# A change to a kernel

A Trainium2 kernel in Tile. Each change is traced through the code before it is run; then its result is given, and at the end why.

## The inputs

The reference program's inputs, by name, type and shape:

~~~text
x: float32 [3125, 256]
src: int32 [50000]
dst: int32 [50000]
edge_attr_2: float32 [50000, 2]
L0_gnn_W_forward: float32 [64, 256]
L0_gnn_W_reverse: float32 [64, 256]
L0_gnn_attn_forward: float32 [1, 4, 64]
L0_mix_Wq: float32 [4, 256, 256]
L0_mix_Wk: float32 [4, 256, 256]
L0_mix_Wv: float32 [4, 256, 256]
L0_mix_Wo: float32 [4, 256, 256]
L0_mix_bo: float32 [4, 256]
L0_mix_ln1_g: float32 [4, 256]
L0_mix_ln1_b: float32 [4, 256]
L0_mix_W1: float32 [4, 256, 1024]
L0_mix_b1: float32 [4, 1024]
L0_mix_W2: float32 [4, 1024, 256]
L0_mix_b2: float32 [4, 256]
L0_mix_ln2_g: float32 [4, 256]
L0_mix_ln2_b: float32 [4, 256]
L0_ffn_gate_w: float32 [256, 8]
L0_ffn_gate_b: float32 [8]
L0_ffn_W1: float32 [8, 256, 512]
L0_ffn_b1: float32 [8, 512]
L0_ffn_W2: float32 [8, 512, 256]
L0_ffn_b2: float32 [8, 256]
L1_gnn_weight: float32 [512, 256]
L1_gnn_bias: float32 [256]
L1_mix_w_qkv: float32 [256, 768]
L1_mix_b_qkv: float32 [768]
L1_mix_kln_g: float32 [32]
L1_mix_kln_b: float32 [32]
L1_mix_vln_g: float32 [32]
L1_mix_vln_b: float32 [32]
L1_mix_w1: float32 [256, 256]
L1_mix_b1: float32 [256]
L1_mix_w2: float32 [256, 256]
L1_mix_b2: float32 [256]
L1_ffn_Wr: float32 [256, 8]
L1_ffn_br: float32 [8]
L1_ffn_W1: float32 [8, 256, 256]
L1_ffn_b1: float32 [8, 256]
L1_ffn_g1: float32 [8, 256]
L1_ffn_be1: float32 [8, 256]
L1_ffn_m1: float32 [8, 256]
L1_ffn_v1: float32 [8, 256]
L1_ffn_W2: float32 [8, 256, 256]
L1_ffn_b2: float32 [8, 256]
L1_ffn_g2: float32 [8, 256]
L1_ffn_be2: float32 [8, 256]
L1_ffn_m2: float32 [8, 256]
L1_ffn_v2: float32 [8, 256]
L1_ffn_Wo: float32 [8, 256, 256]
L1_ffn_bo: float32 [8, 256]
~~~

## The kernel

This version passes the check below. Parts that the changes do not touch are left out, as marked.

~~~python
from contextlib import ExitStack, contextmanager
import concourse.bass as bass
import concourse.tile as tile
from concourse import mybir
from concourse.masks import make_identity
from concourse._compat import with_exitstack
F32 = mybir.dt.float32
I32 = mybir.dt.int32
AF = mybir.ActivationFunctionType
ALU = mybir.AluOpType
AX = mybir.AxisListType
N, E, D = 3125, 50000, 256
P = 125
NT = N // P
ET = E // P
KC = D // 128
# ... lines 17 to 21 left out
NH = 8
DH = D // NH
# ... lines 24 to 46 left out
def bc(ap, axis, n):
    a = ap.unsqueeze(axis)
    shape = list(a.shape)
    shape[axis] = n
    return a.to_broadcast(shape)
Q = 128
LAST = N - (NT - 1) * Q
NPAD = NT * Q
QB = 108
NS = 4 * QB
CH = 16
NCH = NS // CH
C4 = 260
RB, RE = 400, E // 400
SEG = E // 4 + 1
ME = 256
# ... lines 63 to 75 left out
def _windows():
# ... lines 77 to 85 left out
        return next((t for t in range(N) if mean[t] - dev[t] >= k), N - 1)
    wins, a = [], 0
    for b in range(1, QB + 1):
        wide = False
        if b < QB:
            x, y = node(a * Q), min(float(N), node((b + 1) * Q))
            edges = E * ((y / N) ** 0.5 - (x / N) ** 0.5)
# ... lines 93 to 116 left out
    X = pre.tile([Q, NT, D], F32, name="X", tag="X")
# ... lines 118 to 137 left out
def fast_path(ctx: ExitStack, tc: tile.TileContext, i, out, ident, flag, X):
    nc = tc.nc
    const = ctx.enter_context(tc.tile_pool(name="fconst", bufs=1))
    psum = ctx.enter_context(tc.tile_pool(name="fpsum", bufs=1, space=bass.MemoryType.PSUM))
    dram = ctx.enter_context(tc.tile_pool(name="fdram", bufs=1, space=bass.MemoryType.DRAM))
    stat = ctx.enter_context(tc.tile_pool(name="fstat", bufs=3))
    def ps(kind, shape):
        return psum.tile(shape, F32, name=kind, tag=kind, bufs=2)
    iota = const.tile([Q, Q], F32, name="iota", tag="iota")
    nc.gpsimd.iota(iota, pattern=[[1, Q]], base=0, channel_multiplier=0, allow_small_or_imprecise_dtypes=True)
    ones = const.tile([Q, Q], F32, name="ones", tag="ones")
# ... lines 149 to 152 left out
    nc.gpsimd.affine_select(out=earlier, in_=earlier, compare_op=ALU.is_gt, fill=0.0, base=0,
                            pattern=[[1, Q]], channel_multiplier=-1)
# ... lines 155 to 158 left out
    nc.gpsimd.affine_select(out=below, in_=below, compare_op=ALU.is_gt, fill=0.0, base=0,
                            pattern=[[1, NE], [-1, NE]], channel_multiplier=0)
# ... lines 161 to 170 left out
    def col(name, k):
        a = _COLS[name][0] + k
        return cols[:, a:a + 1]
# ... lines 174 to 182 left out
    def rows(t):
        return LAST if t == NT - 1 else Q
# ... lines 185 to 199 left out
        pt = ps("tr", [Q, KC, Q])
# ... lines 201 to 210 left out
    def one_hot(pool, b, n, tag="oh", bufs=2):
        oh = pool.tile([Q, 4, Q], F32, name="oh", tag=tag, bufs=bufs)
# ... lines 213 to 225 left out
    def softmax_of(pool, lg):
        n = lg.shape[1]
        m = pool.tile([Q, n], F32, name="sm_m", tag="sm_m", bufs=2)
        nc.vector.tensor_reduce(m, lg, AX.X, ALU.max)
# ... lines 230 to 232 left out
        nc.vector.tensor_reduce(s, lg, AX.X, ALU.add)
# ... lines 234 to 237 left out
        pt = ps("tr", [NE, n, Q])
# ... lines 239 to 244 left out
            py = ps("acc", [Q, D])
            nc.tensor.matmul(py, cT[:, j, :], bt, start=True, stop=True)
            nc.vector.tensor_tensor(X[:, t0 + j, :], py, X[:, t0 + j, :], ALU.add)
    def add_expert(py, cw, t):
        r = rows(t)
        nc.vector.scalar_tensor_tensor(X[0:r, t, :], py, cw, X[0:r, t, :], op0=ALU.mult, op1=ALU.add)
    slot = const.tile([Q, 2, NT], I32, name="slot", tag="slot")
    gate = const.tile([Q, 2, NT], F32, name="gate", tag="gate")
    used = const.tile([Q, NE], F32, name="used", tag="used")
    nc.gpsimd.iota(used, pattern=[[ST, NE]], base=0, channel_multiplier=0, allow_small_or_imprecise_dtypes=True)
    first = const.tile([Q, NE], F32, name="first", tag="first")
    nc.gpsimd.iota(first, pattern=[[ST, NE]], base=0, channel_multiplier=0, allow_small_or_imprecise_dtypes=True)
# ... lines 257 to 259 left out
    Mall = const.tile([Q, NCH, 4], F32, name="Mall", tag="Mall")
# ... lines 261 to 263 left out
    with ExitStack() as l0:
        wp = l0.enter_context(tc.tile_pool(name="w0", bufs=1))
        g0 = l0.enter_context(tc.tile_pool(name="g0", bufs=1))
        rowQ = g0.tile([Q, QB], I32, name="rowQ", tag="rowQ")
        cnt = g0.tile([Q, QB], F32, name="cnt", tag="cnt")
        mv1, rs1, mv2, rs2 = (g0.tile([Q, NT] + ([2] if k % 2 == 0 else []), F32, name=f"ln{k}", tag=f"ln{k}")
                              for k in range(4))
        nc.vector.memset(mv1, 0.0)
        table = dram.tile([NPAD, 136], F32, name="table", tag="table")
        SEGM = 12 * SEG
        etab = dram.tile([4 * SEGM], F32, name="etab", tag="etab")
        marks = dram.tile([QB * Q + NPAD, 4], F32, name="marks", tag="marks")
        zero = g0.tile([Q, D], F32, name="zero", tag="zero")
# ... lines 277 to 289 stand in the diff
            for c in range(c0, c1):
                held[c] = (e3, srcI, nil, c0 * CH)
        def sort_edges(c0, c1):
            a, z = c0 * CH // 4, c1 * CH // 4
            n, h = z - a, slice(4 * a, 4 * z)
# ... lines 295 to 301 stand in the diff
            nc.vector.scalar_tensor_tensor(own, e3[:, :, 0], -float(NPAD), own, op0=ALU.add, op1=ALU.mult)
            nc.vector.tensor_scalar(src1[:, h], own, float(NPAD), None, op0=ALU.add)
        def quads_of_edges():
            def tmp(name, shape, dt=F32, tag="", p=Q):
                many = {"gt": 3, "acc0": 4, "oh": 2, "vs": 2}.get(tag, 1)
                return g0.tile([p] + shape, dt, name=name, tag=tag, bufs=many)
# ... lines 308 to 329 stand in the diff
            ef = et.rearrange("p j f -> p (j f)")
# ... lines 331 to 345 stand in the diff
            nc.vector.tensor_tensor(up, dF[:, 1:W + 1], dF[:, 0:W], ALU.is_ge)
# ... lines 347 to 352 stand in the diff
                nc.gpsimd.memset(lim[:, 1, q:q + 1], float(z - 1 if z < RB else z))
            low = tmp("low", [NT - 1, SW], tag="oh")
            nc.gpsimd.memset(low, 0.0)
            low0 = tmp("low0", [SEEK[0][1]], tag="acc0")
            nb = tmp("nb", [NT], tag="h3")
            for q, (a, z) in enumerate(SEEK):
                nc.vector.tensor_scalar(low[:, q - 1, 0:z - a] if q else low0, bB[:, a:z], nid[:, q:q + 1], None,
                                        op0=ALU.is_lt)
            nc.vector.tensor_reduce(nb[:, 1:NT], low, AX.X, ALU.add)
            nc.vector.tensor_reduce(nb[:, 0:1], low0, AX.X, ALU.add)
# ... lines 363 to 368 left out
            nc.vector.tensor_reduce(oks[:, 0:1], good, AX.X, ALU.min)
            nc.vector.tensor_scalar(nb, nb, -1.0, 0.0, op0=ALU.add, op1=ALU.max)
            nbI = tmp("nbI", [NT], I32, tag="h5")
            nc.vector.tensor_copy(nbI, nb)
            drow = i["dst"].rearrange("(b j) -> b j", j=RE)
            got = []
            for k, (a, z) in enumerate(((0, 13), (13, 19), (19, NT))):
# ... lines 376 to 389 stand in the diff
            nc.gpsimd.tensor_copy(shift[:, 0:Q - 1], ident[:, 1:Q])
            last = tmp("last", [Q], tag="acc0", p=1)
            nc.gpsimd.memset(last, 0.0)
            nc.gpsimd.memset(last[:, Q - 1:Q], 1.0)
            pn = ps("seg", [Q, NT])
            nc.tensor.matmul(pn, shift, EC[:, 0:NT], start=True, stop=False)
            nc.tensor.matmul(pn, last, EC[0:1, 1:NT + 1], start=False, stop=True)
            mk = tmp("mk", [NT, 4], tag="h7")
            nc.vector.tensor_copy(mk[:, :, 0], nid)
            nc.vector.tensor_copy(mk[:, :, 1], EC[:, 0:NT])
            nc.vector.tensor_copy(mk[:, :, 3], pn)
            deg = tmp("deg", [NT], tag="h2")
            nc.vector.tensor_tensor(deg, mk[:, :, 3], EC[:, 0:NT], ALU.subtract)
# ... lines 403 to 405 left out
            nqI = tmp("nqI", [NT], I32, tag="h5")
            nc.vector.tensor_copy(nqI, deg)
            nc.vector.tensor_scalar(nqI, nqI, 2, None, op0=ALU.logical_shift_right)
            nq = tmp("nq", [NT], tag="h8")
            nc.vector.tensor_copy(nq, nqI)
            pq = ps("seg", [Q, 2, NT])
            nc.tensor.matmul(pq[:, 0, :], earlier, nq, start=True, stop=True)
# ... lines 413 to 421 stand in the diff
            nc.vector.tensor_scalar(nid, nid, float(QB * Q), None, op0=ALU.add)
            nc.vector.tensor_scalar(has, nq, 0.5, None, op0=ALU.is_gt)
            to = tmp("to", [NT], tag="h2")
            nc.vector.tensor_tensor(to, mk[:, :, 2], nid, ALU.subtract)
            nc.vector.tensor_tensor(to, to, has, ALU.mult)
            nc.vector.tensor_tensor(to, to, nid, ALU.add)
            nc.vector.tensor_scalar(to, to, float(QB * Q + NPAD - 1), 0.0, op0=ALU.min, op1=ALU.max)
            toI = tmp("toI", [NT], I32, tag="h5")
            nc.vector.tensor_copy(toI, to)
            for q in range(NT):
                put = nc.gpsimd.indirect_dma_start(
                    out=marks[:, :], out_offset=bass.IndirectOffsetOnAxis(ap=toI[:, q:q + 1], axis=0),
                    in_=mk[:, q, :], in_offset=None)
                tc.add_to_no_dep_group("marks", put.ins)
                tc.declare_no_dep(put.ins, group="marks", reason="no two nodes have the same first quad")
            yield
            mb = tmp("mb", [Q, 4], tag="m0", p=QB)
            nc.sync.dma_start(mb, marks[0:QB * Q, :].rearrange("(b j) c -> b j c", b=QB))
            sc = tmp("sc", [4, Q], tag="m1", p=QB)
            for f in range(4):
                nc.vector.tensor_tensor_scan(sc[:, f, :], mb[:, :, f], mb[:, :, f], 0.0, ALU.max, ALU.max)
            pt = ps("seg", [4, QB])
            nc.tensor.transpose(pt, sc[:, :, Q - 1], ident[0:QB, 0:QB])
            ce = tmp("ce", [QB + 1], tag="acc0", p=4)
            cs = tmp("cs", [QB + 1], tag="acc0", p=4)
            nc.vector.memset(ce[:, 0:1], 0.0)
            nc.vector.tensor_copy(ce[:, 1:QB + 1], pt)
            nc.vector.tensor_tensor_scan(cs, ce, ce, 0.0, ALU.max, ALU.max)
            pt = ps("seg", [QB, 4])
            nc.tensor.transpose(pt, cs[:, 0:QB], ident[0:4, 0:4])
            cr = tmp("cr", [4], tag="h2", p=QB)
# ... lines 453 to 455 left out
            k4 = tmp("k4", [Q], tag="acc0", p=QB)
            nc.gpsimd.iota(k4, pattern=[[1, Q]], base=0, channel_multiplier=Q, allow_small_or_imprecise_dtypes=True)
            fe = tmp("fe", [3, Q], tag="m0", p=QB)
# ... lines 459 to 463 left out
            pt = ps("seg", [Q, 3, QB])
            for f in range(3):
                nc.tensor.transpose(pt[:, f, :], fe[:, f, :], ident[0:QB, 0:QB])
            nc.vector.tensor_copy(cnt, pt[:, 1, :])
            eI = tmp("eI", [2, QB], I32, tag="acc0")
# ... lines 469 to 480 left out
            pe = ps("seg", [Q, 2, QB])
# ... lines 482 to 502 left out
            nc.vector.tensor_reduce(oks[:, 4:5], wide, AX.X, ALU.min)
            rc = tmp("rc", [NC], tag="h5")
            nc.gpsimd.iota(rc, pattern=[[Q, NC]], base=0, channel_multiplier=1, allow_small_or_imprecise_dtypes=True)
# ... lines 506 to 510 left out
            nc.vector.tensor_reduce(ok, oks, AX.X, ALU.min)
            pt = ps("seg", [1, Q])
            nc.tensor.transpose(pt, ok, ident)
            ok1 = tmp("ok1", [1], tag="h7", p=1)
            nc.vector.tensor_reduce(ok1, pt, AX.X, ALU.min)
# ... lines 516 to 518 left out
        with ExitStack() as s:
            tmp = s.enter_context(tc.tile_pool(name="t0", bufs=1))
            quads = quads_of_edges()
            next(quads)
            wcat = tmp.tile([Q, KC, 2, 68], F32, name="wcat", tag="wcat")
            at = tmp.tile([64, 4], F32, name="at", tag="at")
            nc.sync.dma_start(at, i["attnT"])
            pa = ps("seg", [Q, KC, 2, 4])
# ... lines 527 to 533 left out
            for t0, n in TG:
# ... lines 535 to 539 left out
                for j in range(n):
                    x = X[:, t0 + j, :]
                    normed(x, x, mv, rs, j)
                    pt = transposed(x)
                    xt = tmp.tile([Q, KC, Q], F32, name="xt", tag="xt", bufs=3)
                    nc.scalar.copy(xt, pt)
                    pm = ps("mm", [Q, 136])
                    product(pm, [xt[:, k, :] for k in range(KC)],
# ... lines 548 to 554 stand in the diff
            nc.sync.dma_start(tok[e * ST:(e + 1) * ST, :].rearrange("(p r) c -> p r c", p=Q), bc(zero, 1, ST // Q))
            if e == NE - 1:
                nc.sync.dma_start(xtab[NPAD:NPAD + 1, :], zero[0:1, :])
                a = (MT - 4) * ME
                nc.sync.dma_start(yex[a:MT * ME, :].rearrange("(p r) c -> p r c", p=Q), bc(zero, 1, 4 * ME // Q))
        m2 = [g0.tile([Q, CH, 69], F32, name=f"m{k}", tag=f"m{k}") for k in range(2)]
        for k in range(2):
            nc.gpsimd.memset(m2[k][:, :, 68:69], 1.0)
        def chunk(c):
            b0, b1 = c * CH, (c + 1) * CH
            n, k = CH, 8
            q0, q1 = b0 // 4, b1 // 4
            e3, _, nil, first = held[c]
            m = m2[c % 2]
            for h0 in range(b0, b1, 8):
                gt = gts.pop(h0)
# ... lines 571 to 577 left out
            nc.vector.tensor_tensor(sc, sc, bc(nil[:, b0 - first:b1 - first], 2, 4), ALU.add)
            cm = g0.tile([Q, 4], F32, name="cm", tag="cm", bufs=2)
            nc.vector.tensor_reduce(cm, sc.rearrange("p j h -> p h j"), AX.X, ALU.max)
            yield
            pt = ps("seg", [4, Q])
            nc.tensor.transpose(pt, cm, ident)
            m4 = g0.tile([4, 1], F32, name="m4", tag="m4", bufs=2)
            nc.vector.tensor_reduce(m4, pt, AX.X, ALU.max)
            dg = g0.tile([4, 4], F32, name="dg", tag="dg", bufs=2)
            nc.vector.tensor_scalar(dg, ident[:4, :4], m4, None, op0=ALU.mult)
            yield
            pb = ps("seg", [Q, 4])
            nc.tensor.matmul(pb, ones4, dg, start=True, stop=True)
            R = None
            if c:
                nc.vector.tensor_tensor(Mall[:, c, :], pb, Mall[:, c - 1, :], ALU.max)
                R = g0.tile([Q, 4], F32, name="R", tag="R", bufs=2)
                nc.vector.tensor_tensor(R, Mall[:, c - 1, :], Mall[:, c, :], ALU.subtract)
                nc.scalar.activation(R, R, AF.Exp)
            else:
                nc.vector.tensor_copy(Mall[:, c, :], pb)
            w = g0.tile([Q, CH, 4], F32, name="w", tag="w", bufs=2)
# ... lines 600 to 602 left out
            oh = one_hot(g0, q0, q1 - q0)
            for h0 in range(b0, b1, 8):
                v = g0.tile([Q, 8, C4], F32, name="vals", tag="vals0")
# ... lines 606 to 611 left out
                vs = g0.tile([Q, 2, C4], F32, name="vs", tag="vs", bufs=2)
                nc.vector.tensor_tensor(vs, v4[:, :, 0, :], v4[:, :, 1, :], ALU.add)
# ... lines 614 to 618 left out
                        open_seg[w_] = ps("seg", [Q, C4])
# ... lines 620 to 648 left out
        def fetch(c):
            for h0 in range(c * CH, (c + 1) * CH, 8):
                gt = g0.tile([Q, 8, 136], F32, name="gt", tag="gt", bufs=3)
                _, srcI, _, first = held[c]
                for b in range(h0, h0 + 8):
                    gather(gt[:, b - h0, :], table, srcI, b - first)
                gts[h0] = gt
        big = l0.enter_context(tc.tile_pool(name="big", bufs=1))
        work = l0.enter_context(tc.tile_pool(name="work", bufs=2))
        hT = big.tile([Q, KC, NT, Q], F32, name="hT", tag="hT")
        scale = float(DH) ** -0.25
# ... lines 660 to 671 left out
        def mixer():
            deviations(mv1, rs1, 0, NT)
            begun = None
            for l in range(L):
# ... lines 676 to 708 left out
                def queries(u):
# ... lines 710 to 712 left out
                    pq = ps("mm", [Q, n, D])
# ... lines 714 to 736 left out
                cx = [ps("acc", [Q, D + 1]) for _ in range(2)]
# ... lines 738 to 757 left out
                for a in range(2):
                    cn.append(work.tile([Q, D], F32, name="cn", tag="h", bufs=3))
# ... lines 760 to 764 left out
                for k in range(KC):
                    cT.append(work.tile([Q, 2, Q], F32, name="cT", tag="qT"))
# ... lines 767 to 770 left out
                pc = ps("acc", [Q, 2, Q])
# ... lines 772 to 779 left out
                    pm = ps("acc", [Q, D])
# ... lines 781 to 785 left out
                for u, (t0, n) in enumerate(units):
                    q = qs.pop(u)
                    qT = []
                    for j in range(n):
                        pt = transposed(q[:, j, :])
                        qT.append(work.tile([Q, KC, Q], F32, name="qT", tag="qT"))
# ... lines 792 to 795 left out
                        py = ps("acc", [Q, D])
# ... lines 797 to 809 left out
                for c, (t0, n) in enumerate(chunks):
                    nxt = chunks[c + 1][1] if c + 1 < len(chunks) else 0
                    gT = big.tile([Q, NF, n * Q], F32, name="gT", tag="kv", bufs=2)
                    if l == L - 1:
                        late.insert(0, fold(t0, n))
                    w = width(t0, n)
                    for f in range(NF):
                        pm = ps("mm", [Q, w])
                        product(pm, [w1[:, k, f * 128:(f + 1) * 128] for k in range(KC)],
                                [hT[:, k, t0:t0 + n, :].rearrange("p j c -> p (j c)")[:, 0:w] for k in range(KC)])
                        nc.scalar.activation(gT[:, f, 0:w], pm, AF.Gelu, bias=col("b1", l * NF + f))
                        if f % 2 and f // 2 < nxt:
                            ff.rows(c + 1, f // 2)
                        yield 0.45 * n / NT / NF
                    if c == len(chunks) - 1 and l < L - 1:
                        begun = Keys(l + 1)
                        begun.rows(0)
                    for j in range(n):
                        t = t0 + j
                        r = rows(t)
                        py = ps("acc", [r, D])
# ... lines 831 to 837 left out
                    if l == L - 1:
                        late.append(dispatch(t0, n))
                if l < L - 1:
                    deviations(mv1, rs1, EARLY + 6, 3)
        class Keys:
            def __init__(self, l):
                self.l = l
                self.hn = big.tile([Q, NT, D + 1], F32, name="hn", tag="kv", bufs=2)
                nc.vector.memset(self.hn[:, :, D:D + 1], 1.0)
            def rows(self, t):
                h = self.hn[:, t, 0:D]
                normed(h, X[:, t, :], mv1, rs1, t)
                pt = transposed(h)
                for k in range(KC):
                    nc.scalar.activation(hT[:, k, t, :], pt[:, k, :], AF.Identity,
                                         bias=col("ln1_b", self.l * KC + k), scale=col("ln1_g", self.l * KC + k))
        class Forward:
            def __init__(self, l, chunks, w1, w2, b2):
                self.l, self.chunks, self.b2 = l, chunks, b2
            def rows(self, c, j):
                t, l = self.chunks[c][0] + j, self.l
                h = work.tile([Q, D], F32, name="h2", tag="h", bufs=3)
# ... lines 860 to 879 stand in the diff
        nc.sync.dma_start(wt, i["gate_w"].rearrange("(k p) e -> p k e", p=Q))
        gb = row_load(g0, "gate_b")
        FA = g0.tile([Q, NCH, 4], F32, name="FA", tag="FA")
        def end_of_edges():
            for _ in todo:
                pass
            nc.vector.tensor_tensor(FA, Mall, bc(Mall[:, NCH - 1, :], 1, NCH), ALU.subtract)
            nc.scalar.activation(FA, FA, AF.Exp)
        def fold(t0, n):
            xs = X[:, t0:t0 + n, :]
            x0 = g0.tile([Q, 4, D], F32, name="x0", tag="gt", bufs=3)
# ... lines 891 to 893 left out
            ac = g0.tile([Q, 4, C4], F32, name="ac", tag="gt", bufs=3)
# ... lines 895 to 899 left out
            F = g0.tile([Q, 4, 4], F32, name="F", tag="F", bufs=2)
            for j in range(n):
                nc.vector.tensor_copy(F[:, j, :], FA[:, closed[t0 + j], :])
            den = g0.tile([Q, 4, 4], F32, name="den", tag="den", bufs=2)[:, 0:n]
# ... lines 904 to 911 left out
        def dispatch(t0, n):
# ... lines 913 to 915 left out
            hd = g0.tile([Q, 4, D], F32, name="hd", tag=f"m{t0 // 4 % 2}")
            pg = ps("seg", [Q, n, NE])
# ... lines 918 to 926 left out
            def small(name):
                return g0.tile([Q, 4, NE], F32, name=name, tag=name, bufs=2)[:, 0:n, :]
            lg = small("lg")
            nc.vector.tensor_tensor(lg, pg, bc(gb, 1, n), ALU.add)
            ov = g0.tile([Q, 2, 4, NE, NE], F32, name="over", tag="gt", bufs=3)
# ... lines 932 to 938 left out
            nc.vector.tensor_reduce(took, over, AX.X, ALU.add)
            nc.vector.tensor_scalar(took, took, 1.5, None, op0=ALU.is_lt)
            yield
            if t0 + n == NT:
                nc.gpsimd.affine_select(out=took[:, n - 1, :], in_=took[:, n - 1, :], compare_op=ALU.is_gt, fill=0.0,
                                        base=LAST, pattern=[[0, NE]], channel_multiplier=-1)
            pp = ps("seg", [Q, 2, n, NE])
            nc.tensor.matmul(pp[:, 0], earlier, took, start=True, stop=True)
            nc.tensor.matmul(pp[:, 1], ones, took, start=True, stop=True)
# ... lines 948 to 956 left out
            nc.vector.tensor_reduce(sf[:, 0, :], sel, AX.X, ALU.min)
            nc.vector.tensor_scalar(sf[:, 0, :], sf[:, 0, :], BIG, None, op0=ALU.add)
            nc.vector.tensor_tensor(sel, took, at, ALU.mult)
            nc.vector.tensor_reduce(sf[:, 1, :], sel, AX.X, ALU.max)
            nc.vector.tensor_copy(slot[:, :, t0:t0 + n], sf)
            for j in range(n):
                r = rows(t0 + j)
# ... lines 964 to 970 left out
            softmax_of(g0, lg)
            cw = small("cw")
            nc.vector.tensor_tensor(cw, took, lg, ALU.mult)
            for k in range(2):
                nc.vector.tensor_tensor(sel, at, bc(sf[:, k, :], 2, NE), ALU.is_equal)
# ... lines 976 to 986 stand in the diff
                clear(cleared)
                cleared += 1
            if late:
                for _ in range(2 if len(late) > 1 else 1):
                    with queued():
                        if late and next(late[0], 0) == 0:
                            late.pop(0)
            while due is not None and done >= due:
                with queued():
                    due = next(todo, (0, None))[1]
        for rest in late:
# ... lines 998 to 1001 left out
    lp = ctx.enter_context(tc.tile_pool(name="lp", bufs=1))
    xT = lp.tile([Q, KC, NT, Q], F32, name="xnT", tag="xnT")
    def weights(name, n, k=KC):
        t = lp.tile([Q, k, n], F32, name=f"w_{name}", tag=f"w_{name}")
        nc.sync.dma_start(t, i[name].rearrange("(k p) c -> p k c", p=Q))
        return t
    def layer1_weights():
        w = {}
        w["qkv"] = weights("m_wqkv", 3 * D)
        w["kvb"] = row_load(lp, "kv_b")
        lng = row_load(lp, "kvln_g").rearrange("p (s d) -> p s d", s=2)
        lnb = row_load(lp, "kvln_b").rearrange("p (s d) -> p s d", s=2)
# ... lines 1014 to 1016 left out
        w["gb"] = row_load(lp, "g_bias")
        mb2 = row_load(lp, "m_b2")
        w["br"] = row_load(lp, "br")
# ... lines 1020 to 1022 left out
        w["fbo"] = lp.tile([NE, D], F32, name="fbo", tag="fbo")
        nc.sync.dma_start(w["fbo"], i["f_bo"])
        hm = lp.tile([Q, KC + 1, 2 * NH], F32, name="hm", tag="hm")
        for k in range(KC + 1):
            v = (w["qkv"][:, k, D:3 * D] if k < KC else w["kvb"]).rearrange("p (h d) -> p h d", d=DH)
            nc.vector.tensor_reduce(hm[:, k, :], v, AX.X, ALU.add)
            nc.vector.tensor_scalar(hm[:, k, :], hm[:, k, :], 1.0 / DH, None, op0=ALU.mult)
            nc.vector.tensor_tensor(v, v, bc(hm[:, k, :], 2, DH), ALU.subtract)
        yield w
        nc.vector.tensor_tensor(w["gb"], w["gb"], mb2, ALU.add)
        w["qT"] = lp.tile([Q, KC, D], F32, name="wqT", tag="wqT")
# ... lines 1034 to 1055 left out
    with ExitStack() as l0e:
        ew = l0e.enter_context(tc.tile_pool(name="ew", bufs=2))
# ... lines 1058 to 1063 left out
        be = cols_of("e_b1").rearrange("p (e f) -> p f e", f=HB)
        def table_of_tiles():
            def tmp(name, shape, dt=F32):
                return ew.tile([Q] + shape, dt, name=name, tag=name, bufs=1)
            tiles, ti = tmp("tiles", [NE]), tmp("ti", [NE], I32)
# ... lines 1069 to 1137 left out
        def turned(hr):
# ... lines 1139 to 1142 left out
            hT = ew.tile([Q, KC, ME], F32, name="hTe", tag="hTe")
# ... lines 1144 to 1146 left out
        def tiles_of_experts(k0, k1):
            nonlocal l1w
            loaded = {k: load(k) for k in range(k0, min(k0 + 3, k1))}
            hT = turned(loaded[k0][2])
            for k in range(k0, k1):
                w1, w2, _, b2 = loaded.pop(k)
                gT = ew.tile([Q, HB, ME], F32, name="egT", tag="egT")
                for f in range(HB):
                    pm = ps("mm", [Q, ME])
                    product(pm, [w1[:, c, f * 128:(f + 1) * 128] for c in range(KC)], [hT[:, c, :] for c in range(KC)])
                    nc.scalar.activation(gT[:, f, :], pm, AF.Gelu,
                                         bias=be[:, f, k:k + 1] if k < NE else b1[:, k - NE, f:f + 1])
                if k + 1 < k1:
                    hT = turned(loaded[k + 1][2])
                py = ps("acc", [Q, 2, D])
# ... lines 1162 to 1171 left out
                next(table, None)
                if k >= 9 and k % 3 == 0:
                    l1w = next(ready, l1w)
# ... lines 1175 to 1183 left out
    wk = ctx.enter_context(tc.tile_pool(name="wk", bufs=2))
# ... lines 1185 to 1189 left out
    def norms_of_experts():
        for s in ("1", "2"):
            g = lp.tile([Q, NE * KC], F32, name=f"bn_s{s}", tag=f"bn_s{s}")
            nc.scalar.activation(g, cols_of("f_v" + s), AF.Sqrt, bias=eps3)
            nc.vector.reciprocal(g, g)
            nc.vector.tensor_tensor(g, g, cols_of("f_g" + s), ALU.mult)
            b = lp.tile([Q, NE * KC], F32, name=f"bn_b{s}", tag=f"bn_b{s}")
            nc.vector.tensor_tensor(b, cols_of("f_b" + s), cols_of("f_m" + s), ALU.subtract)
            nc.vector.tensor_tensor(b, b, g, ALU.mult)
            nc.vector.tensor_tensor(b, b, cols_of("f_be" + s), ALU.add)
            bn.append((g, b))
    ENT = [(0, 2), (2, 3)] + [(t, 4) for t in range(5, NT, 4)]
# ... lines 1202 to 1209 stand in the diff
        if g < len(ENT):
            t0, n = ENT[g]
            yes[g] = wk.tile([Q, 8, D], F32, name="ye", tag="gt1", bufs=3)
            for j in range(n):
                r = rows(t0 + j)
# ... lines 1215 to 1218 left out
    def add_y(t):
        g = ENT_OF[t]
        t0, n = ENT[g]
        r = rows(t)
# ... lines 1223 to 1228 left out
        if t == t0 + n - 1:
            a, b, c = (rsx[:, k, t0:t0 + n] for k in range(3))
            nc.scalar.activation(a, mvx[:, t0:t0 + n, 1], AF.Sqrt, bias=eps5)
# ... lines 1232 to 1235 left out
    def norm_y(t):
        xn = wk.tile([Q, D], F32, name="xn", tag="h", bufs=2)
        nc.scalar.activation(xn, X[:, t, :], AF.Identity, scale=rsx[:, 0, t:t + 1], bias=rsx[:, 1, t:t + 1])
        pt = transposed(xn)
        nc.scalar.copy(xT[:, :, t, :], pt)
        nc.scalar.activation(X[:, t, :], X[:, t, :], AF.Identity, scale=rsx[:, 2, t:t + 1], bias=rsx[:, 1, t:t + 1])
    def product_y(t):
# ... lines 1243 to 1245 left out
        py = ps("seg", [Q, D])
        product(py, [xT[:, k, t, :] for k in range(KC)], [l1w["g"][:, KC + k, :] for k in range(KC)])
        nc.scalar.copy(yts[t0][:, t - t0, :], py)
        if t == t0 + n - 1:
            nc.sync.dma_start(xtab[t0 * Q:(t0 + n) * Q, :].rearrange("(t p) c -> p t c", p=Q), yts.pop(t0)[:, 0:n, :])
    def keys_values():
# ... lines 1252 to 1264 stand in the diff
                ks_ = c4("kv").rearrange("p s (h d) -> p s h d", d=DH)
                kv, sq = ks_[:, 0], ks_[:, 1]
                nc.vector.tensor_tensor(kv.rearrange("p h d -> p (h d)"), pm, l1w["kvb"], ALU.add)
                nc.scalar.activation(sq, kv, AF.Square)
                va = wk.tile([Q, 2 * NH], F32, name="va", tag="va")
# ... lines 1270 to 1280 stand in the diff
        sv = lp.tile([Q, 2], F32, name="sumv", tag="sumv")
        cf = l1w["cf"]
        for a in range(2):
            nc.vector.tensor_copy(sv[:, a:a + 1], cx[a][:, Q:Q + 1])
            nc.vector.tensor_tensor(cb[:, a, :], cx[a][:, 0:Q], cf[:, 0, :], ALU.mult)
# ... lines 1286 to 1290 left out
        contexts.append(cb)
# ... lines 1292 to 1299 left out
    kvsteps, due = keys_values(), 0
    for t in range(NT):
# ... lines 1302 to 1306 left out
        while due < 0.75 * t - 0.5:
            next(kvsteps)
            due += 1
    norms_of_experts()
    def mixer1():
# ... lines 1312 to 1319 left out
        wf = lp.tile([Q, KC, D], F32, name="wf", tag="wf")
        bf = lp.tile([Q, KC], F32, name="bf", tag="bf")
        for a in range(KC):
# ... lines 1323 to 1325 left out
            pb = ps("mm", [Q, 1])
            product(pb, [G[:, k, a * Q:(a + 1) * Q] for k in range(KC)], [col("q_b", k) for k in range(KC)])
# ... lines 1328 to 1343 left out
                py = ps("acc", [r, D])
# ... lines 1345 to 1372 left out
    def experts():
        ahead = iter(())
        for m, ts in enumerate(BACK):
            t0, n = ts[-1], len(ts)
            w = width(t0, n)
            if m == 0:
                while not complete.issuperset(ts):
                    yield None
                ahead = route(ts)
# ... lines 1382 to 1388 left out
            ahead, begun = iter(()), False
            for e in range(NE):
                if e >= 3 and nxt and not begun and complete.issuperset(nxt):
                    ahead, begun = route(nxt), True
                h = [xc[:, k, 0:w] for k in range(KC)]
                for s in range(2):
                    hn = c4(f"fh{s}")
                    for a in range(KC):
# ... lines 1397 to 1399 left out
                        nc.scalar.activation(hn[:, a, 0:w], pm, AF.Relu, bias=bn[s][1][:, c:c + 1],
                                             scale=bn[s][0][:, c:c + 1])
# ... lines 1402 to 1408 left out
                    py = ps("acc", [r, D])
# ... lines 1410 to 1414 left out
        py = ps("acc", [Q, D])
        product(py, [xT[:, k, q, :] for k in range(KC)], [l1w["g"][:, k, :] for k in range(KC)])
        o = wk.tile([Q, D], F32, name="o", tag="h", bufs=2)
        nc.scalar.activation(o, ac, AF.Copy, scale=rdeg[:, q:q + 1])
# ... lines 1419 to 1429 left out
    fetched, hot, segs, sums = {}, {}, {}, {}
# ... lines 1431 to 1445 left out
    def sum_group(g):
        with queued():
            oh, gt = hot.pop(g), fetched.pop(g)
# ... lines 1449 to 1453 left out
                    segs[w] = ps("seg", [Q, D])
# ... lines 1455 to 1460 left out
    def to_buckets1(w, sg):
        for q, mask in reversed(shares(w)):
            if q not in sums:
                sums[q] = wk.tile([Q, D], F32, name="sum", tag="sum", bufs=4)
# ... lines 1465 to 1490 left out
def general_path(ctx: ExitStack, tc: tile.TileContext, i, out, x0):
    nc = tc.nc
    const = ctx.enter_context(tc.tile_pool(name="const", bufs=1))
    psum = ctx.enter_context(tc.tile_pool(name="psum", bufs=1, space=bass.MemoryType.PSUM))
    dram = ctx.enter_context(tc.tile_pool(name="dram", bufs=1, space=bass.MemoryType.DRAM))
    def ps(kind, shape):
        bufs = {"tr": 2, "mm": 2, "acc": 2, "eq": 1, "seg": 1}[kind]
        return psum.tile(shape, F32, name=kind, tag=kind, bufs=bufs)
# ... lines 1499 to 1501 left out
    before = const.tile([P, P], F32, name="before", tag="before")
    nc.gpsimd.memset(before, 1.0)
    nc.gpsimd.affine_select(out=before, in_=before, compare_op=ALU.is_gt, fill=0.0, base=0,
                            pattern=[[-1, P]], channel_multiplier=1)
    below = const.tile([P, NE, NE], F32, name="below", tag="below")
    nc.gpsimd.memset(below, 1.0)
    nc.gpsimd.affine_select(out=below, in_=below, compare_op=ALU.is_gt, fill=0.0, base=0,
                            pattern=[[1, NE], [-1, NE]], channel_multiplier=0)
    spare = const.tile([P, 1], F32, name="spare", tag="spare")
    nc.gpsimd.iota(spare, pattern=[[0, 1]], base=N, channel_multiplier=1,
                   allow_small_or_imprecise_dtypes=True)
# ... lines 1513 to 1518 left out
    zero = const.tile([P, C0], F32, name="zero", tag="zero")
# ... lines 1520 to 1522 left out
    def col(name, k):
        a = _COLS[name][0] + k
        return cols[:, a:a + 1]
# ... lines 1526 to 1560 left out
        pt = ps("tr", [128, KC, P])
# ... lines 1562 to 1585 left out
        pg = ps("seg", [P, c])
# ... lines 1587 to 1598 left out
    with ExitStack() as l0:
        X = x0[0:P]
# ... lines 1601 to 1615 left out
        at = wp.tile([64, 4], F32, name="at", tag="at")
        nc.sync.dma_start(at, i["attnT"])
        pa = ps("seg", [128, KC, 2, 4])
# ... lines 1619 to 1651 left out
        pt = ps("seg", [4, P])
# ... lines 1653 to 1657 left out
        pm = ps("seg", [P, 4])
# ... lines 1659 to 1684 left out
        big = l0.enter_context(tc.tile_pool(name="big", bufs=1))
        work = l0.enter_context(tc.tile_pool(name="work", bufs=2))
        hT = big.tile([128, KC, NT, P], F32, name="hT", tag="hT")
        scale = float(DH) ** -0.25
        for l in range(L):
# ... lines 1690 to 1705 left out
            for t in range(NT):
# ... lines 1707 to 1709 left out
                for k in range(KC):
                    nc.scalar.activation(hT[:, k, t, :], pt[:, k, :], AF.Identity,
                                         bias=col("ln1_b", l * KC + k), scale=col("ln1_g", l * KC + k))
# ... lines 1713 to 1727 left out
            cx = [ps("acc", [128, 129]) for _ in range(2)]
# ... lines 1729 to 1752 left out
            for t0 in range(0, NT, 2):
                n = min(2, NT - t0)
                pq = ps("mm", [P, n, D])
# ... lines 1756 to 1774 left out
                    py = ps("acc", [P, D])
# ... lines 1776 to 1786 left out
                        nc.vector.tensor_scalar(hc[:, k, j, :], pt[:, k, :], col("ln2_g", l * KC + k),
                                                col("ln2_b", l * KC + k), op0=ALU.mult, op1=ALU.add)
# ... lines 1789 to 1796 left out
                    py = ps("acc", [P, D])
# ... lines 1798 to 1802 left out
    X = x0[0:P]
# ... lines 1804 to 1840 left out
        pg = ps("seg", [P, NT, NE])
# ... lines 1842 to 1851 left out
            pt = ps("seg", [NE, n, P])
# ... lines 1853 to 1857 left out
                py = ps("acc", [P, D])
# ... lines 1859 to 1863 left out
    with ExitStack() as l0e:
        ep = l0e.enter_context(tc.tile_pool(name="ep", bufs=1))
        ew = l0e.enter_context(tc.tile_pool(name="ew", bufs=2))
# ... lines 1867 to 1870 left out
        of = over.rearrange("p t e f -> p t (e f)")
# ... lines 1872 to 1893 left out
                    py = ps("acc", [P, D])
                    product(py, [gT[:, f, j * P:(j + 1) * P] for f in range(NB)], [w2[:, f, :] for f in range(NB)])
                    add_expert(X, py, cw, t0 + j, e)
    with ExitStack() as l1:
        lp = l1.enter_context(tc.tile_pool(name="lp", bufs=1))
        work = l1.enter_context(tc.tile_pool(name="work1", bufs=2))
# ... lines 1900 to 1932 left out
        cx = [ps("acc", [128, 128]) for _ in range(2)]
        for t in range(NT):
            pm = ps("mm", [P, 2 * D])
            product(pm, [xT[:, k, t, :] for k in range(KC)], [wqkv[:, k, D:3 * D] for k in range(KC)])
            kv = work.tile([P, 2 * NH, DH], F32, name="kv", tag="kv")
# ... lines 1938 to 1981 left out
                py = ps("acc", [P, D])
# ... lines 1983 to 2002 left out
                py = ps("acc", [P, D])
# ... lines 2004 to 2015 left out
    with ExitStack() as l1e:
        ep = l1e.enter_context(tc.tile_pool(name="ep1", bufs=1))
        ew = l1e.enter_context(tc.tile_pool(name="ew1", bufs=2))
# ... lines 2019 to 2032 left out
        for e in range(NE):
# ... lines 2034 to 2038 left out
            for t0, n in CHUNKS:
                h = [xT[:, k, t0:t0 + n, :].rearrange("p j c -> p (j c)") for k in range(KC)]
                for s in range(2):
                    hn = ew.tile([128, KC, n * P], F32, name=f"fh{s}", tag=f"fh{s}")
                    for a in range(KC):
# ... lines 2044 to 2046 left out
                        nc.scalar.activation(hn[:, a, :], pm, AF.Relu, bias=bn[s][1][:, c:c + 1],
                                             scale=bn[s][0][:, c:c + 1])
# ... lines 2049 to 2051 left out
                    py = ps("acc", [P, D])
# ... lines 2053 to 2057 left out
def kernel(**inputs):
# ... lines 2059 to 2076 left out
    rows = {
# ... lines 2078 to 2108 left out
~~~

## The check

Each version is built for the chip and then run in the instruction-level simulator with its race detector on. The run must end, and the outputs must be finite and agree with the reference within bounds. A version can fail by a data race, a semaphore race, a deadlock, NaN or inf, wrong values, a read of memory that it has not written, or a refusal by the build. The simulator fills memory that was never written with NaN and refuses most reads of bytes that still belong to an earlier tile. Tile gives a tile its slot at its first write; tiles of one tag take their slots in the order in which the code first writes them, while other ready work may be reordered; a deadlock over slots is found when the kernel is built. The race detector takes semaphore waits and drains, with what follows from them, as order. Queue order serves between TensorE's matmuls and transposes, except in the row-tile case below; on another engine it does not order a compute instruction's write after an earlier compute instruction's read, whatever the distance. It also counts as data races, when nothing orders them, two engines on one PSUM bank and 32-partition quadrant, reads included; two matmuls from different row tiles of one tiling mode into one bank and quadrant; and two Pool instructions in which different Q7 cores both read or both write the same 16 partitions, the cores being counted from each operand's start partition. A wait on an engine's compute instruction covers its earlier compute instructions. Most reads of SBUF or PSUM bytes last written under another tensor's name are refused, padding included.

## Change 1, to the kernel above

~~~diff
--- before.py
+++ after.py
@@ -277,13 +277,14 @@
         nc.vector.memset(zero, 0.0)
         oks = const.tile([Q, 8], F32, name="oks", tag="oks")
         nc.vector.memset(oks, 1.0)
-        READ = [(0, 3)] + [(c, c + 4) for c in range(3, NCH, 4)]
+        READ = [(0, 3), (3, 9), (9, 18), (18, NCH)]
+        FIRST = 0.085
         held = {}
         def read_edges(c0, c1):
             rows12 = etab.rearrange("(r c) -> r c", c=12)
-            es = g0.tile([Q, CH, 12], F32, name="es", tag="es", bufs=2)
-            srcI = g0.tile([Q, 4 * CH], I32, name="srcI", tag="srcI", bufs=2)
-            nil = g0.tile([Q, 4 * CH], F32, name="nil", tag="nil", bufs=2)
+            es = g0.tile([Q, 9 * CH // 4, 12], F32, name="es", tag="es", bufs=2)
+            srcI = g0.tile([Q, 9 * CH], I32, name="srcI", tag="srcI", bufs=2)
+            nil = g0.tile([Q, 9 * CH], F32, name="nil", tag="nil", bufs=2)
             for b in range(c0 * CH // 4, c1 * CH // 4):
                 gather(es[:, b - c0 * CH // 4, :], rows12, rowQ, b)
             e3 = es.rearrange("p b (j f) -> p (b j) f", f=3)
@@ -295,7 +296,7 @@
             e3, srcI, nil, _ = held[c0]
             e3 = e3[:, 0:4 * n, :]
             nc.vector.tensor_copy(srcI[:, 0:4 * n], e3[:, :, 0])
-            own = g0.tile([Q, CH, 4], F32, name="own", tag="own")[:, 0:n, :]
+            own = g0.tile([Q, 9 * CH // 4, 4], F32, name="own", tag="own")[:, 0:n, :]
             nc.vector.tensor_tensor(own, bc(cnt[:, a:z], 2, 4), bc(iota[:, 0:4], 1, n), ALU.is_gt)
             own = own.rearrange("p b j -> p (b j)")
             nc.vector.tensor_scalar(nil[:, 0:4 * n], own, -1.0, 1e30, op0=ALU.add, op1=ALU.mult)
@@ -308,22 +309,16 @@
             P1 = Q - 3
             W = E // P1
             bI = tmp("bI", [RB], I32, tag="m0", p=1)
-            nc.sync.dma_start(bI, i["dst"].rearrange("(o b j) -> o b j", o=1, j=RE)[:, :, 0])
+            nc.scalar.dma_start(bI, i["dst"].rearrange("(o b j) -> o b j", o=1, j=RE)[:, :, 0])
             dI = tmp("dI", [W + 1], I32, tag="gt", p=P1)
             nc.gpsimd.memset(dI[:, W:W + 1], NPAD)
             d2 = i["dst"].rearrange("(p j) -> p j", p=P1)
-            nc.sync.dma_start(dI[:, 0:W], d2)
-            nc.sync.dma_start(dI[0:P1 - 1, W:W + 1], d2[1:P1, 0:1])
+            nc.scalar.dma_start(dI[:, 0:W], d2)
+            nc.scalar.dma_start(dI[0:P1 - 1, W:W + 1], d2[1:P1, 0:1])
             sI = tmp("sI", [W], I32, tag="gt", p=P1)
             nc.scalar.dma_start(sI, i["src"].rearrange("(p j) -> p j", p=P1))
             at2 = tmp("at2", [W, 2], tag="gt", p=P1)
             nc.scalar.dma_start(at2, i["edge_attr_2"].rearrange("(p j) w -> p j w", p=P1))
-            bF = tmp("bF", [RB], tag="vs", p=1)
-            nc.vector.tensor_copy(bF, bI)
-            pb = ps("seg", [Q, RB])
-            nc.tensor.matmul(pb, ones[0:1, :], bF, start=True, stop=True)
-            bB = tmp("bB", [RB], tag="m0")
-            nc.vector.tensor_copy(bB, pb)
             et = tmp("et", [W, 3], tag="m1", p=P1)
             nc.gpsimd.tensor_copy(et[:, :, 0], sI)
             nc.gpsimd.tensor_copy(et[:, :, 1:3], at2)
@@ -331,15 +326,21 @@
             for k in range(4):
                 a = k * SEGM
                 if k:
-                    nc.scalar.dma_start(etab[a:a + 3 * W - 3 * k].rearrange("(p j) -> p j", p=1), ef[0:1, 3 * k:3 * W])
+                    nc.gpsimd.dma_start(etab[a:a + 3 * W - 3 * k].rearrange("(p j) -> p j", p=1), ef[0:1, 3 * k:3 * W])
                     a += 3 * W - 3 * k
                 q = 1 if k else 0
-                nc.scalar.dma_start(etab[a:a + 3 * W * (P1 - q)].rearrange("(p j) -> p j", j=3 * W), ef[q:P1, :])
+                nc.gpsimd.dma_start(etab[a:a + 3 * W * (P1 - q)].rearrange("(p j) -> p j", j=3 * W), ef[q:P1, :])
                 a += 3 * W * (P1 - q)
-                nc.scalar.dma_start(etab[a:(k + 1) * SEGM].rearrange("(p j) -> p j", p=1), zero[0:1, 0:(k + 1) * SEGM - a])
-            nc.scalar.dma_start(marks[0:QB * Q, :].rearrange("(p a r) c -> p a (r c)", p=QB, a=2),
+                nc.gpsimd.dma_start(etab[a:(k + 1) * SEGM].rearrange("(p j) -> p j", p=1), zero[0:1, 0:(k + 1) * SEGM - a])
+            nc.gpsimd.dma_start(marks[0:QB * Q, :].rearrange("(p a r) c -> p a (r c)", p=QB, a=2),
                                 bc(zero[0:QB, :], 1, 2))
             yield
+            bF = tmp("bF", [RB], tag="vs", p=1)
+            nc.vector.tensor_copy(bF, bI)
+            pb = ps("seg", [Q, RB])
+            nc.tensor.matmul(pb, ones[0:1, :], bF, start=True, stop=True)
+            bB = tmp("bB", [RB], tag="m0")
+            nc.vector.tensor_copy(bB, pb)
             dF = tmp("dF", [W + 1], tag="gt", p=P1)
             nc.vector.tensor_copy(dF, dI)
             up = tmp("up", [W], tag="gt", p=P1)
@@ -347,6 +348,8 @@
             nc.vector.tensor_reduce(oks[0:P1, 1:2], up, AX.X, ALU.min)
             nid = tmp("nid", [NT], tag="h1")
             nc.gpsimd.iota(nid, pattern=[[Q, NT]], base=0, channel_multiplier=1, allow_small_or_imprecise_dtypes=True)
+            nidI = tmp("nidI", [NT], I32, tag="h11")
+            nc.gpsimd.iota(nidI, pattern=[[Q, NT]], base=0, channel_multiplier=1)
             lim = tmp("lim", [2, NT], tag="h2")
             for q, (a, z) in enumerate(SEEK):
                 nc.gpsimd.memset(lim[:, 0, q:q + 1], float(a))
@@ -376,14 +379,14 @@
                 g = tmp("got", [z - a, RE], I32, tag="gt" if k else "vals0")
                 for q in range(a, z):
                     gather(g[:, q - a, :], drow, nbI, q)
-                    got.append(g[:, q - a, :])
+                got.append((a, g))
             yield
             EC = tmp("EC", [NT + 1], tag="h6")
             nc.gpsimd.memset(EC[:, NT:NT + 1], float(E))
-            for q in range(NT):
-                gf = tmp("gf", [RE], tag="oh")
-                nc.vector.tensor_scalar(gf, got[q], nid[:, q:q + 1], None, op0=ALU.is_lt)
-                nc.vector.tensor_reduce(EC[:, q:q + 1], gf, AX.X, ALU.add)
+            for a, g in got:
+                z = a + g.shape[1]
+                nc.vector.tensor_tensor(g, g, bc(nidI[:, a:z], 2, RE), ALU.is_lt)
+                nc.vector.tensor_reduce(EC[:, a:z], g, AX.X, ALU.add)
             nc.vector.scalar_tensor_tensor(EC[:, 0:NT], nb, float(RE), EC[:, 0:NT], op0=ALU.mult, op1=ALU.add)
             shift = tmp("shift", [Q], tag="acc0")
             nc.gpsimd.memset(shift, 0.0)
@@ -413,9 +416,7 @@
             nc.tensor.matmul(pq[:, 1, :], ones, nq, start=True, stop=True)
             tot = tmp("tot", [NT + 1], tag="h9")
             nc.vector.memset(tot[:, 0:1], 0.0)
-            nc.vector.tensor_copy(tot[:, 1:NT + 1], pq[:, 1, :])
-            for q in range(1, NT):
-                nc.vector.tensor_tensor(tot[:, q + 1:q + 2], tot[:, q:q + 1], tot[:, q + 1:q + 2], ALU.add)
+            nc.vector.tensor_tensor_scan(tot[:, 1:NT + 1], ones[:, 0:NT], pq[:, 1, :], 0.0, ALU.mult, ALU.add)
             nc.vector.tensor_tensor(mk[:, :, 2], pq[:, 0, :], tot[:, 0:NT], ALU.add)
             nc.vector.tensor_scalar(oks[:, 2:3], tot[:, NT:NT + 1], float(QB * Q), None, op0=ALU.is_le)
             has = tmp("has", [NT], tag="h10")
@@ -548,7 +549,6 @@
                             [wcat[:, k].rearrange("p a b -> p (a b)") for k in range(KC)])
                     nc.scalar.copy(tb[:, j, :], pm)
                 nc.sync.dma_start(table[t0 * Q:(t0 + n) * Q, :].rearrange("(t p) c -> p t c", p=Q), tb[:, 0:n, :])
-                next(quads, None)
         def clear(e):
             with queued():
                 nc.vector.memset(zero, 0.0)
@@ -860,20 +860,30 @@
                 normed(h, X[:, t, :], mv2, rs2, t)
                 pt = transposed(h)
                 for k in range(KC):
-                    nc.vector.tensor_scalar(hT[:, k, t, :], pt[:, k, :], col("ln2_g", l * KC + k),
-                                            col("ln2_b", l * KC + k), op0=ALU.mult, op1=ALU.add)
+                    nc.scalar.activation(hT[:, k, t, :], pt[:, k, :], AF.Identity,
+                                         bias=col("ln2_b", l * KC + k), scale=col("ln2_g", l * KC + k))
                 nc.vector.tensor_tensor(X[:, t, :], X[:, t, :], self.b2, ALU.add)
         def edges():
+            for due in (0.007, 0.0225, 0.0245, 0.0255):
+                next(quads)
+                yield None, due
+            read_edges(*READ[0])
+            yield None, 0.05
+            sort_edges(*READ[0])
+            for ahead in range(2):
+                fetch(ahead)
+            read_edges(*READ[1])
+            yield None, FIRST
             steps = 5 + 3 * CH // 8
             for c in range(NCH):
                 for j, _ in enumerate(chunk(c)):
-                    yield c, 0.08 + 0.75 * (c + (j + 1) / steps) / NCH
+                    yield c, FIRST + (0.83 - FIRST) * (c + (j + 1) / steps) / NCH
                 for part in READ:
                     if c + 2 == part[0]:
                         sort_edges(*part)
                 if c + 2 < NCH:
                     fetch(c + 2)
-                for part in READ:
+                for part in READ[2:]:
                     if c + 3 == part[0]:
                         read_edges(*part)
         wt = g0.tile([Q, KC, NE], F32, name="wt", tag="wt")
@@ -976,11 +986,7 @@
                 nc.vector.tensor_tensor(sel, sel, cw, ALU.mult)
                 nc.vector.tensor_reduce(gate[:, k, t0:t0 + n], sel, AX.X, ALU.add)
             yield
-        read_edges(*READ[0])
-        sort_edges(*READ[0])
-        for ahead in range(2):
-            fetch(ahead)
-        done, due, todo, late, cleared = 0.0, 0.08, edges(), [], 0
+        done, due, todo, late, cleared = 0.0, 0.0, edges(), [], 0
         for step in mixer():
             done += step / L
             if cleared < NE and done >= 0.1 + 0.07 * cleared:
@@ -1202,8 +1208,8 @@
     ENT_OF = {t0 + j: g for g, (t0, n) in enumerate(ENT) for j in range(n)}
     mvx = lp.tile([Q, NT, 2], F32, name="mvx", tag="mvx")
     rsx = lp.tile([Q, 3, NT], F32, name="rsx", tag="rsx")
-    kvs = [lp.tile([Q, 4, Q + 1], F32, name=f"kvs{k}", tag=f"kvs{k}") for k in range(3)]
-    for k in range(3):
+    kvs = [lp.tile([Q, 4, Q + 1], F32, name=f"kvs{k}", tag=f"kvs{k}") for k in range(4)]
+    for k in range(4):
         nc.vector.memset(kvs[k][:, :, Q:Q + 1], 1.0)
     yes, yts = {}, {}
     def fetch_y(g):
@@ -1252,13 +1258,13 @@
         cx = [ps("acc", [Q, Q + 1]) for _ in range(2)]
         ks = ps("seg", [Q, 2, Q + 1])
         def sums(t):
-            kv, r = kvs[t % 3], rows(t)
+            kv, r = kvs[t % 4], rows(t)
             se = dict(start=(t == 0), stop=(t == NT - 1))
             for a in range(2):
                 nc.tensor.matmul(cx[a], kv[0:r, 2 + a, 0:Q], kv[0:r, a, :], **se)
             nc.tensor.matmul(ks.rearrange("p a c -> p (a c)"), ones[0:r, :], kv[0:r, 0:2, :].rearrange("p a c -> p (a c)"),
                              **se)
-        for t in range(NT + 2):
+        for t in range(NT + 3):
             if t < NT:
                 pm = ps("mm", [Q, 2 * D])
                 product(pm, [xT[:, k, t, :] for k in range(KC)], [l1w["qkv"][:, k, D:3 * D] for k in range(KC)])
@@ -1270,11 +1276,11 @@
                 nc.vector.tensor_reduce(va, sq, AX.X, ALU.add)
                 nc.scalar.activation(va, va, AF.Sqrt, bias=eps5, scale=1.0 / DH)
                 nc.vector.reciprocal(va, va)
-                nc.vector.tensor_tensor(kvs[t % 3][:, :, 0:Q].rearrange("p g (h d) -> p g h d", d=DH),
+                nc.vector.tensor_tensor(kvs[t % 4][:, :, 0:Q].rearrange("p g (h d) -> p g h d", d=DH),
                                         kv.rearrange("p (g h) d -> p g h d", g=4),
                                         bc(va, 2, DH).rearrange("p (g h) d -> p g h d", g=4), ALU.mult)
-            if t >= 2:
-                sums(t - 2)
+            if t >= 3:
+                sums(t - 3)
             yield
         cb = lp.tile([Q, 2, Q], F32, name="cb1", tag="four")
         c2 = lp.tile([Q, Q], F32, name="cb2", tag="cb2")
~~~

### Trace

1. Hunks in diff order.
 - READ becomes (0,3),(3,9),(9,18),(18,NCH). FIRST is new. es, srcI, nil (g0, bufs=2) grow.
 - own (g0) grows to 36 quads.
 - bI and dI loads move from sync to scalar. The block bF/pb/bB (tags vs, seg, m0) moves behind the first `yield`. The etab and marks fills move from scalar to gpsimd.
 - nidI is new, int32, tag h11.
 - got holds (a, g) pairs. The 25 compare/reduce pairs become three in-place int32 compares and three reduces into EC. Tag oh loses gf.
 - tot becomes one tensor_tensor_scan with ones (SBUF) and pq[:, 1, :] (PSUM).
 - `next(quads, None)` leaves the TG loop.
 - Forward.rows uses scalar.activation Identity from the PSUM tile pt.
 - edges() now drives quads, the first read_edges, sort_edges and fetch. Later reads use READ[2:].
 - The direct read/sort/fetch before the mixer go; due starts at 0.0.
 - kvs goes from 3 to 4 tiles, with sums(t-3) and NT+3 trips.

2. READ arithmetic. QB=108, NS=432, CH=16, NCH=27. The parts have 3, 6, 9 and 9 chunks. The largest part has 9*16=144 columns and 36 quads, which match `9 * CH` and `9 * CH // 4`. Part (18,27) reads quads 72 to 107, indices 0 to 35. These fit.

3. Trips of edges. Before c=0: read (0,3), sort (0,3), fetch 0 and 1, read (3,9). At c=1, `c + 2 == 3` sorts (3,9), then fetch(3) uses held[3], which exists. At c=6, `c + 3 == 9` reads (9,18). That third es takes the slot of part 0, last used in chunk 2. At c=7 it is sorted, then fetch(9). At c=15 (18,27) is read into part 1's slot, last used at chunk 8. At c=16 it is sorted. At c=24 `c + 2 < NCH` holds for 26, the last fetch. The rotation closes.

4. In-place compare. g is [Q, z-a, RE] int32, nidI[:, a:z] is broadcast over RE, and EC[:, a:z] receives the sum. The three pieces 0..13, 13..19, 19..25 cover NT=25 columns. Node numbers stay below 2^24, so VectorE's fp32 arithmetic is exact. nidI is written by its iota before the read. Counts up to 125 are exact. Whether the builder objects to an int32 input with an F32 output is not shown; the output is F32.

5. Scan. State = ones*state + pq gives tot[k+1] = tot[k] + pq[k], what the loop produced. tot[:, 0:1] is memset to 0. Only one tensor input lies in PSUM, which the Trainium skill page on PSUM requires of VectorE. Closes.

6. DMA queues. The loads carry no cast and may go on scalar. etab and marks fills are plain copies, legal from gpsimd. `zero` is also rewritten by clear(); those are Tile accesses of one tile and are ordered. Closes.

7. Activation. Identity with per-partition scale and bias computes scale*x+bias, the same as mult then add. ScalarE may read PSUM and write SBUF. Closes.

8. kvs. Tile t%4 is written at trip t and read by sums(t-3+3) at trip t+3; trip t+4 rewrites it. Last trip is t=27, sums(24), with stop at NT-1=24. All 25 are summed. The addition is 4*129*4=2064 bytes per partition. es, srcI, nil and own add 1920+640+640+320=3520. The pool totals cannot be formed from the printed lines.

9. Does delaying quads alter the order of first writes in shared tags? quads_of_edges allocates with `g0.tile([p] + shape, dt, name=name, tag=tag, bufs=many)`, and `many` comes from `{"gt": 3, "acc0": 4, "oh": 2, "vs": 2}.get(tag, 1)`. So tags m0 and m1 have one slot each. Users of m0 in the printed lines of quads: bI, bB, mb, fe. Users of m1: et, sc. After the TG loop and def clear, the code has `m2 = [g0.tile([Q, CH, 69], F32, name=f"m{k}", tag=f"m{k}") for k in range(2)]` and at once `nc.gpsimd.memset(m2[k][:, :, 68:69], 1.0)`. These use the same pool and the same tags.

10. Old order on m0. The first next(quads) wrote bI and bB. The others ran in the TG loop, so mb and fe came before the m2 memset. m2[0] was then the tag's holder for the chunks, and later hd. This order had no cycle.

11. New order on m0. `next(quads)` inside the `with` stops at the first yield, having written, of the tiles on m0 and m1, bI and et only. The TG loop advances nothing. Then m2[0] is memset: it is the second tile of m0. Then edges(), stepped only from the mixer loop, executes `next(quads)`, which writes bF from bI, then bB: `bB = tmp("bB", [RB], tag="m0")`, `nc.vector.tensor_copy(bB, pb)`. So the first-write order in the printed lines is bI, m2[0], bB, mb, fe.

12. Can m2[0] get the slot? It waits for bI's release, after its last reader `nc.vector.tensor_copy(bF, bI)`. bF's tag vs is free and the copy reads only bI. So this wait can be met, if the scheduler lets the copy go ahead of the memset on another engine. Suppose it does; m2[0] then owns m0.

13. Can bB get the slot after it? m2[0] is released only after all its accessors. `m = m2[c % 2]` in chunk(c) makes chunks 0, 2, ..., 26 accessors. Does chunk 0 depend on bB? `gt = gts.pop(h0)` comes from fetch, which gathers table with srcI. srcI comes from es, which read_edges gathers through rowQ. rowQ is a quads result, as is cnt, printed as `nc.vector.tensor_copy(cnt, pt[:, 1, :])`, from fe, itself an m0 tile. cnt feeds own, nil and then the scores. The chain behind fe runs through mb, marks, toI, nb, low and bB. So m2[0]'s release needs the chunks, they need cnt, cnt needs fe, and fe and bB need the slot m2[0] holds.

14. Is there an escape through another slot or reordering? m0 has bufs=1 in both calls (g0 is opened with bufs=1), and tiles of one tag are first written in code order, so bB cannot pass m2[0]. The memset cannot be postponed behind bB. m1 has the same form: et, m2[1], then sc, where sc feeds ce, cs and cr and through them cnt. Two cycles, independent of timing.

15. Other shared tags. vals0 is written by got (k=0) before `vals` in chunk 0, gt by dF, up and got before fetch, oh by low before one_hot, as edges() finishes quads first. fold and dispatch come late. These keep their order. Whether four `next(quads)` without a default meet enough yields depends on lines left out.

16. Weighing. Arithmetic, scans, part rotation and the kvs ring hold. The certain fault is the order on tags m0 and m1: the m2 memsets now stand between the first part of quads and its rest. The slot cycle exists on every schedule and would be found when the kernel is built. The forecast is a deadlock over slots, ahead of any value question.

Verdict before the run: it deadlocks (chance of passing: 3 in 100).

### Result

The version deadlocked.

~~~text
DeadlockException: Deadlock detected!
Tile bB_609 (needed by I-610, InstTensorCopy from kernel.py::343) is waiting for a slot of tag 'm0' of pool 'g0' (bufs=1); all of that tag's slots are held by m0_546.
Tile acc_9975 (needed by I-9976, InstMatmult from kernel.py::206) is waiting for a slot of tag 'acc' (without tag= or offset=, a tile's tag is its name) of pool 'fpsum' (bufs=2); all of that tag's slots are held by acc_9955, acc_9965.
Tile h2_10267 (needed by I-10268, InstTensorScalarPtr from kernel.py::198) is waiting for a slot of tag 'h' of pool 'work' (bufs=3); all of that tag's slots are held by h2_10066, h2_10096, h2_10222.
If the tiles on a line above must be live at the same time, raise bufs= for their tag or give some of them another tag.
  line 2111, in kernel: with tile.TileContext(nc) as tc:
~~~

## Trying a fix

Steps 11 to 14 found this: `bB_609` waits on tag 'm0' of pool 'g0', bufs=1, held by `m0_546`, which is `m2[0]`. The 'acc' and 'h' lines are likely consequences. Both `m2` tiles need first writes after the quads; tag m1 has the same slip.

~~~diff
--- before.py
+++ after.py
@@ -558,7 +558,5 @@
                 a = (MT - 4) * ME
                 nc.sync.dma_start(yex[a:MT * ME, :].rearrange("(p r) c -> p r c", p=Q), bc(zero, 1, 4 * ME // Q))
-        m2 = [g0.tile([Q, CH, 69], F32, name=f"m{k}", tag=f"m{k}") for k in range(2)]
-        for k in range(2):
-            nc.gpsimd.memset(m2[k][:, :, 68:69], 1.0)
+        m2 = []
         def chunk(c):
             b0, b1 = c * CH, (c + 1) * CH
@@ -875,4 +873,7 @@
             read_edges(*READ[1])
             yield None, FIRST
+            for k in range(2):
+                m2.append(g0.tile([Q, CH, 69], F32, name=f"m{k}", tag=f"m{k}"))
+                nc.gpsimd.memset(m2[k][:, :, 68:69], 1.0)
             steps = 5 + 3 * CH // 8
             for c in range(NCH):
~~~

In the printed lines tag m0 now runs bI, bB, mb, fe, m2[0], and m1 runs et, sc, m2[1], so no quads tile waits for a chunk. Both memsets precede chunk 0, and `hd` still comes later. No tile grows. What remains is a fault that the deadlock hid: the int32 compare and reduce, a race on a left-out line, or another slot cycle in the mixer if the 'acc' line is independent. Passing is more likely than not. Chance of passing: 72 in 100.

The patched version passed the check.

The pass confirms that moving both `m2` allocations and memsets behind the quads clears all three waits, so the 'acc' and 'h' lines needed no mending of their own. The simulator ran it, not a chip. The patch cures the fault and keeps every line of the change; it gives up only the early point of the two memsets. They could also stand directly after the four `next(quads)`. The m1 half was not tested alone.

## Why change 1 failed

The rule that decides the case comes from the check's statement: a tile gets its slot at its first write, and tiles of one tag are first written in the order in which the code writes them. The same memsets stood in the passing kernel. They were protected there because `next(quads, None)` in the TG loop had already advanced the generator past its own tiles on those two tags, as far as the printed lines show.

On a chip. The build stops while the instructions are being ordered, so no program exists and nothing reaches a chip.

The trace in hindsight. The forecast of a deadlock over slots was right. Steps 9 to 13 decided it: the users of the tag and the new first-write order, both as far as printed, and the dependence of chunk 0 on `cnt` all hold. Step 14's second ring, through `sc`, fits the code, but the message does not list it and no run took it alone; the patched version moves both tiles. Steps 10, 13 and 15 rest in part on left-out lines: the extent of `TG`, the writer of `rowQ` with the links from `mb` to `fe`, and the number of yields. The patched version keeps the four `next(quads)` calls, the wider buffers, the scan, the int32 compare and the four `kvs` tiles, so the doubts on those are settled for the check.

To carry over. When a change postpones the first writes of temporaries that share a one-buffer tag with a long-lived tile, list the first writes of that tag in the new code order. Then check that no tile placed after the long-lived one is needed before that one can be released.
